# A change to a kernel

A Trainium2 kernel in raw Bass. Each change is traced through the code before it is run; then its result is given, and at the end why.

## The inputs

From the reference program:

~~~python
kernel_name = 'mk_gnn_preln_d2_gnn_r32_e39a25'
~~~

The reference program's inputs, by name, type and shape:

~~~text
x: float32 [3125, 128]
src: int32 [103125]
dst: int32 [103125]
edge_attr_64: float32 [103125, 64]
L0_gnn_W1: float32 [128, 256]
L0_gnn_a_src1: float32 [256]
L0_gnn_a_dst1: float32 [256]
L0_gnn_b1: float32 [256]
L0_gnn_W2: float32 [256, 128]
L0_gnn_a_src2: float32 [128]
L0_gnn_a_dst2: float32 [128]
L0_gnn_b2: float32 [128]
L1_gnn_W: float32 [128, 128]
L1_gnn_att_src: float32 [128]
L1_gnn_att_dst: float32 [128]
L1_gnn_bias: float32 [128]
L1_gnn_We: float32 [64, 128]
L1_gnn_be: float32 [128]
~~~

## The kernel

This version passes the check below. Parts that the changes do not touch are left out, as marked.

~~~python
from collections import namedtuple
from contextlib import ExitStack
import concourse.bass as bass
from concourse import mybir
def gat_stack_kernel(nc, x, edges, apart, W1, a_src1, a_dst1, b1, W2, a_src2, a_dst2, b2,
                     W3, a_src3, a_dst3, b3, out):
    fp32, bf16 = mybir.dt.float32, mybir.dt.bfloat16
    i32, u8, fp8 = mybir.dt.int32, mybir.dt.uint8, mybir.dt.float8e3
    ALU, ACT, AX = mybir.AluOpType, mybir.ActivationFunctionType, mybir.AxisListType
    MAX_OVER_PARTITIONS = bass.bass_isa.ReduceOp.max
    N, D = x.shape
    E = edges.shape[0]
    H1 = W1.shape[1]
    KH = H1 // 128
    P = 125
    T = N // P
    WQ = 5
    NW = N // WQ
    WC = T * WQ
    WG = NW // P
    TW = P // WQ
    SLOTS = 256
    REAL = SLOTS - WQ
    KC = SLOTS // 128
# ... lines 25 to 31 left out
    CD = CT * P
    CW = CD // WQ
    RING = 8
# ... lines 35 to 37 left out
    EX = EP + T
    U = 10
# ... lines 40 to 43 left out
    MAGIC = 12582912.0
    assert T * P == N and NW * WQ == N and WG * P == NW and EP * P == E and NS * SAMPLE == EP
    assert EX % U == 0 and WC == P
# ... lines 47 to 49 left out
    WMAX = 21
    COLS = 128
    OH = COLS * WMAX * KC
    SCRATCH = 13312
# ... lines 54 to 59 left out
    with ctx:
        def sb(name, shape, dt=fp32):
            return ctx.enter_context(nc.sbuf_tensor(name, shape, dt))
        def sem(name):
            return ctx.enter_context(nc.semaphore(name))
# ... lines 65 to 71 left out
        scratch = sb("scratch", [128, SCRATCH])
        edge_sb = sb("edge_sb", [P, EP, 2], i32)
        gathered = sb("gathered", [P, WG, SLOTS * 2], i32)
        gath4 = gathered[:, :, :].rearrange("p g (e c) -> p g e c", c=2)
        key_lo = sb("key_lo", [128, WG, P, KC], bf16)
        key_col = sb("key_col", [128, WG, P, KC], bf16)
# ... lines 78 to 95 left out
        win_base = sb("win_base", [P, WG])
        start_f = sb("start_f", [P, WG])
        start_i = sb("start_i", [P, WG], i32)
        covered = sb("covered", [P, 2])
# ... lines 100 to 108 left out
        mvc = sb("mvc", [P, CT, 2])
        rstd = sb("rstd", [P, T])
        nbias = sb("nbias", [P, T])
        numbers = sb("numbers", [P, P])
        neghalf = sb("neghalf", [P, T])
        ab = [sb(f"ab{L}", [P, T, 2]) for L in range(3)]
        ext = sb("ext", [P, 2])
        extg = [sb(f"extg{i}", [P, 2]) for i in range(2)]
        ext_all = sb("ext_all", [P, 2])
        wide_ext = [sb(f"wide_ext{i}", [P, 2]) for i in range(2)]
        spread = [sb(f"spread{i}", [P, 2]) for i in range(2)]
        within = sb("within", [P, 3])
        span = sb("span", [P, 3])
        a_neg = sb("a_neg", [P, T])
        a_leak = sb("a_leak", [P, T])
        tau_a = sb("tau_a", [P, 1])
        sigma = [sb(f"sigma{i}", [P, 1]) for i in range(2)]
        tau = [sb(f"tau{i}", [P, 1]) for i in range(2)]
        shift = [sb(f"shift{i}", [P, 1]) for i in range(2)]
        a_unit = [sb(f"a_unit{i}", [P, T]) for i in range(2)]
        b_low = [sb(f"b_low{i}", [P, T]) for i in range(2)]
        b_cut = [sb(f"b_cut{i}", [P, T]) for i in range(2)]
        b_rest = sb("b_rest", [P, T])
        g_row = [sb(f"g_row{i}", [P, T]) for i in range(2)]
        r_src = [sb(f"r_src{i}", [P, T]) for i in range(2)]
        r_neg = [sb(f"r_neg{i}", [P, T]) for i in range(2)]
        e_src = [sb(f"e_src{i}", [P, T]) for i in range(2)]
        back_of = [sb(f"back_of{i}", [P, T]) for i in range(2)]
        e_top = sb("e_top", [P, CT])
        uv = sb("uv", [P, 2, CT])
        back = sb("back", [P, CT])
        kappa = sb("kappa", [P, T])
        rz = sb("rz", [P, CT])
        featT0 = sb("featT0", [D, CT * P])
        ga = [gathered[:, :, :].rearrange("p g e -> p (g e)").bitcast(fp32)[:, i * CD:(i + 1) * CD] for i in range(2)]
        ext_rows = gathered[:, :, :].rearrange("p g e -> p (g e)").bitcast(fp32)[:, 2 * CD:2 * CD + 2 * P]
        sc_b = scratch[:, :].bitcast(bf16)
        win_dst = hA[:, :, :].rearrange("p t f -> p (t f)")[:, 0:NW]
        after_first = scratch[0:P, 0:NW]
        steps = scratch[0:P, NW:NW + NS + 1]
        step_up = scratch[0:P, 704:704 + P]
        below = scratch[0:P, 832:832 + WG * NS].rearrange("p (g k) -> p g k", g=WG)
# ... lines 151 to 156 stand in the diff
                   for i in range(2)]
        g_lo, g_col, g_hi, g_dst, g_win, g_shift = (scratch[0:P, i * EX:(i + 1) * EX] for i in range(6))
        g_at = 6 * EX
        g_iota = scratch[0:P, g_at:g_at + WQ * WC]
        g_plane = scratch[0:P, g_at + 640:g_at + 640 + WQ * WC]
        g_kept = scratch[0:P, g_at + 1280 + U * 3 * P:g_at + 1440 + U * 3 * P].bitcast(fp8)[:, 0:WQ * WC].rearrange(
            "p (t w q) -> p t w q", t=T, w=WQ)
        g_hot = scratch[0:P, g_at + 1280:g_at + 1280 + U * 3 * P].bitcast(bf16).rearrange(
            "p (u k c) -> p u k c", u=U, k=6)
        ring = [scratch[0:P, i * CD:(i + 1) * CD] for i in range(RING + 1)]
        slot = [ring[s % RING if s < T - 1 else RING] for s in range(T)]
        at = (RING + 1) * CD
        top_a = scratch[0:P, at:at + CD]
        rest_sb = scratch[0:P, at + CD:at + 2 * CD]
        side_b = rest_sb
        at += 2 * CD
        raw = scratch[0:P, at:at + CT * HW].rearrange("p (t f) -> p t f", f=HW)
        at += CT * HW
        agg = scratch[0:P, at:at + CT * D].rearrange("p (t f) -> p t f", f=D)
        at += CT * D
        gn = scratch[0:P, at:at + CT * D].rearrange("p (t f) -> p t f", f=D)
        at += CT * D
        featT = scratch[0:D, at:at + CD]
        at += CD
        h1T = scratch[:, at:at + KH * CD].rearrange("p (k n) -> p k n", k=KH)
        at += KH * CD
# ... lines 183 to 189 stand in the diff
        zk = ps[0:P, SMALL + 24:SMALL + 24 + 3 * CT].rearrange("p (i t) -> p i t", i=3)
        def tiles(at, n=CT, width=P, rows=P):
            return ps[0:rows, at:at + 128 * n].rearrange("p (t c) -> p t c", c=128)[:, :, 0:width]
        def acc_at(t):
            return 512 * (t // 3) + HW * (t % 3)
        ROWU, TOP1, TOP0, WORK, NEW = 1024, 1664, 2304, 3072, 3072
        ROWV = TOP1
        def work_at(i):
            return WORK + 128 * i
        def new_at(t):
            return NEW + 512 * (t // 3) + AW * (t % 3)
        acc3 = [ps[0:P, 0:3 * HW].rearrange("p (t f) -> p t f", f=HW),
                ps[0:P, 512:512 + 2 * HW].rearrange("p (t f) -> p t f", f=HW)]
        new3 = [ps[0:P, NEW:NEW + 3 * AW].rearrange("p (t f) -> p t f", f=AW),
                ps[0:P, NEW + 512:NEW + 512 + 2 * AW].rearrange("p (t f) -> p t f", f=AW)]
        PREP, VEC, CNT, COV = 2560, 2048, 3584, 3648
        DIF, KEYS0, KEYS_AT = 3072, (0, 512), (3584, 3584 + KC * P)
        G0T, AB0 = 3584, 3584 + 4 * P
        HALF = [(0, 12, 0), (12, WMAX, 2048)]
        LAST_AT = 3072
        IOTA = 1536
        iota_ps = ps[:, IOTA:IOTA + COLS * LANES // 2].bitcast(bf16).rearrange("p (c n) -> p c n", c=COLS)
        def place(t, j):
            return LAST_AT if j and t == NT - 1 else HALF[j][2]
        edges_in = sem("edges_in")
        x_in = sem("x_in")
        weights_in = sem("weights_in")
        consts = sem("consts")
        iota_ready = sem("iota_ready")
        iota_copied = sem("iota_copied")
        dve_consts = sem("dve_consts")
        before_ok = sem("before_ok")
        steps_ps = sem("steps_ps")
        steps_sb = sem("steps_sb")
        first_in = sem("first_in")
        before_sum = sem("before_sum")
        start_lin = sem("start_lin")
# ... lines 227 to 232 stand in the diff
        held_lin = sem("held_lin")
        general_ok = sem("general_ok")
        keys_T = sem("keys_T")
        keys_sb = sem("keys_sb")
        prep_T = sem("prep_T")
        prep_sb = sem("prep_sb")
        prep_v = sem("prep_v")
        prep_done = sem("prep_done")
        hots_ok = sem("hots_ok")
        half_ok = [sem("half0_ok"), sem("half1_ok")]
        half_out = [sem("half0_out"), sem("half1_out")]
        gen_lin = sem("gen_lin")
        gen_hots = sem("gen_hots")
        gen_mm = sem("gen_mm")
        gen_sum = sem("gen_sum")
        gen_kept = sem("gen_kept")
        gen_out = sem("gen_out")
        gen_over = sem("gen_over")
        gen_plane = sem("gen_plane")
        gen_stored = sem("gen_stored")
        counts_done = sem("counts_done")
        g0_ready = sem("g0_ready")
        g0_T = sem("g0_T")
        g0_sb = sem("g0_sb")
        ab0_ps = sem("ab0_ps")
        ab_ready = sem("ab_ready")
        h_ones = sem("h_ones")
        ext_lin = sem("ext_lin")
        ext_ready = sem("ext_ready")
        ext_out = sem("ext_out")
        ext_in = sem("ext_in")
        extg_ready = sem("extg_ready")
        scal_lin = sem("scal_lin")
        sig_ready = sem("sig_ready")
        unit_ready = sem("unit_ready")
        cut_ready = sem("cut_ready")
        back_low = sem("back_low")
        all_ready = sem("all_ready")
        within_lin = sem("within_lin")
        mode_ready = sem("mode_ready")
        b2_added = sem("b2_added")
# ... lines 274 to 389 left out
        def _(sp):
# ... lines 391 to 394 left out
            for k in range(KH):
                sp.dma_start(b1c[:, k:k + 1], b1[128 * k:128 * (k + 1)].unsqueeze(1)).then_inc(weights_in, 16)
            for i, a in enumerate((a_src1, a_dst1)):
                for k in range(KH):
                    sp.dma_start(av1[:, k, i:i + 1], a[128 * k:128 * (k + 1)].unsqueeze(1)).then_inc(weights_in, 16)
            for v, pair in ((av2, (a_src2, a_dst2)), (av3, (a_src3, a_dst3))):
                for i, a in enumerate(pair):
                    sp.dma_start(v[:, i:i + 1], a.unsqueeze(1)).then_inc(weights_in, 16)
            sp.dma_start(b2r[:, :], b2.unsqueeze(0).broadcast_to([P, D])).then_inc(weights_in, 16)
            sp.dma_start(b3r[:, :], b3.unsqueeze(0).broadcast_to([P, D])).then_inc(weights_in, 16)
            sp.wait_ge(first_in, 16)
            sp.dma_start(xr[:, :, :], x_v).then_inc(x_in, 16)
            sp.wait_ge(gather_in, 16 * (WG - 1))
# ... lines 408 to 417 left out
            def ga_load(q):
# ... lines 419 to 424 left out
                sp.dma_start(ga[q % 2], g_d[L, c * CD:(c + 1) * CD].unsqueeze(0).broadcast_to([P, CD])
# ... lines 426 to 429 left out
            def spread_extremes(e):
                sp.wait_ge(ext_out, 16 * (e + 1))
                sp.dma_start(ext_rows, ext_d[e, :].unsqueeze(0).broadcast_to([P, 2 * P])).then_inc(ext_in, 16)
# ... lines 433 to 466 left out
            def careful():
# ... lines 468 to 471 left out
                with sp.If(sp.value_load(general[0:1, 0:1], min_val=0, max_val=1)):
                    with sp.Fori(0, P) as b:
                        first = sp.snap(b * WQ * WQ)
                        sp.wait_ge(gen_plane, b + 1)
                        sp.dma_start(rest_d[:, :, bass.ds(first, WQ * WQ)],
# ... lines 477 to 483 left out
                                sp.wait_ge(rest_pe, (L * NC + c) * T + s + 1)
                                sp.dma_start(rest_sb, rest_d[:, bass.ds(tile, 1), bass.ds(first, CD)].rearrange(
                                    "p t d -> p (t d)")).then_inc(rest_in, 16)
                for c in range(NC):
                    sp.wait_ge(careful_y, c + 1)
                    sp.dma_start(out_v[:, c * CT:(c + 1) * CT, :], xr[:, c * CT:(c + 1) * CT, :]).then_inc(out_done, 16)
                sp.wait_ge(out_done, 16 * (2 * NC + 1))
            sp.wait_ge(mode_ready, 1)
            with sp.If(sp.value_load(slow[0:1, 0:1], min_val=0, max_val=1)):
                careful()
            sp.wait_ge(out_done, 16 * (NC + 1))
        @block.gpsimd
        def _(pool):
            g = nc.gpsimd
            g.iota(win_dst, [[WQ, NW]], 0, channel_multiplier=0,
                   allow_small_or_imprecise_dtypes=True).then_inc(consts, 1)
            g.iota(win_base[:, :], [[WQ * P, WG]], 0, channel_multiplier=WQ,
                   allow_small_or_imprecise_dtypes=True).then_inc(consts, 1)
            g.iota(gath4[:, :, REAL:SLOTS, :], [[WQ * P, WG], [1, WQ], [0, 2]], 0,
                   channel_multiplier=WQ).then_inc(consts, 1)
            g.memset(ident[:, :], 1.0).then_inc(consts, 1)
            pool.wait_ge(consts, 4)
            g.affine_select(out=ident[:, :], in_=ident[:, :], compare_op=ALU.is_equal, fill=0.0, base=0,
                            pattern=[[-1, 128]], channel_multiplier=1).then_inc(consts, 1)
            pool.wait_ge(consts, 5)
            g.affine_select(out=step_up, in_=ident[0:P, 0:P], compare_op=ALU.not_equal, fill=-1.0, base=1,
                            pattern=[[-1, P]], channel_multiplier=1).then_inc(consts, 1)
            g.memset(neghalf[:, :], -0.5).then_inc(consts, 1)
            g.iota(numbers[:, :], [[1, P]], 0, channel_multiplier=0,
                   allow_small_or_imprecise_dtypes=True).then_inc(consts, 1)
            g.iota(iota_t, [[1, COLS], [0, LANES]], 0, channel_multiplier=0,
                   allow_small_or_imprecise_dtypes=True).then_inc(iota_ready, 1)
            pool.wait_ge(consts, N_CONSTS)
            pool.wait_ge(starts_ok, 1)
            for i in range(WG):
                g.indirect_dma_start(gathered[:, i, 0:2 * REAL], None, edges,
                                     bass.IndirectOffsetOnAxis(ap=start_i[:, i:i + 1], axis=0)
                                     ).then_inc(gather_in if i else first_in, 16)
            def norm_scalars(S, var, mean, r, nb, half, n):
                g.tensor_scalar(r, var, EPS, None, ALU.add).then_inc(S.ln_pool, 1)
                pool.wait_ge(S.ln_pool, n + 1)
                g.tensor_tensor(r, r, half, ALU.pow).then_inc(S.ln_pool, 1)
# ... lines 526 to 531 stand in the diff
                most, least = extg[L % 2][:, 0:1], extg[L % 2][:, 1:2]
                high, low = wide_ext[L % 2][:, 0:1], wide_ext[L % 2][:, 1:2]
                width, margin = spread[L % 2][:, 0:1], spread[L % 2][:, 1:2]
                n = 5 * L
                pool.wait_ge(extg_ready, L + 1)
                g.tensor_tensor(width, most, least, ALU.add).then_inc(scal_lin, 1)
                g.tensor_scalar(sigma[L % 2][:, :], most, least, (1.0 - SLOPE) / 2, ALU.subtract,
                                ALU.mult).then_inc(scal_lin, 1)
                pool.wait_ge(scal_lin, n + 1)
                g.tensor_scalar(margin, width, 0.5 if L else 0.0, None, ALU.mult).then_inc(scal_lin, 1)
                pool.wait_ge(scal_lin, n + 3)
                g.tensor_scalar(wide_ext[L % 2][:, :], extg[L % 2][:, :], margin, None, ALU.add).then_inc(scal_lin, 1)
                pool.wait_ge(scal_lin, n + 4)
                g.tensor_scalar(tau_a[:, :], low, 0.3, None, ALU.mult).then_inc(scal_lin, 1)
                pool.wait_ge(scal_lin, n + 5)
                g.tensor_scalar(tau[L % 2][:, :], high, -0.7, tau_a[:, :], ALU.mult, ALU.add).then_inc(sig_ready, 1)
            def units(L, t0, t1):
                g.tensor_scalar(a_unit[L % 2][:, t0:t1], ab[L][:, t0:t1, 0], wide_ext[L % 2][:, 1:2], 1.0 / UNIT,
                                ALU.add, ALU.mult).then_inc(unit_ready, 1)
            def cuts(L, t0, t1):
                g.tensor_scalar(b_cut[L % 2][:, t0:t1], ab[L][:, t0:t1, 1], wide_ext[L % 2][:, 1:2], 1.0 - SLOPE,
                                ALU.min, ALU.mult).then_inc(cut_ready, 1)
            def backs(L, t0, t1, n):
                if t0 == 0:
                    pool.wait_ge(sig_ready, L + 1)
                    g.tensor_tensor(shift[L % 2][:, :], sigma[L % 2][:, :], tau[L % 2][:, :], ALU.add).then_inc(back_lin, 1)
                g.tensor_scalar(b_low[L % 2][:, t0:t1], ab[L][:, t0:t1, 1], wide_ext[L % 2][:, 1:2], None, ALU.subtract)
                pool.wait_ge(cut_ready, n + 1)
                g.tensor_tensor(b_rest[:, t0:t1], ab[L][:, t0:t1, 1], b_cut[L % 2][:, t0:t1],
                                ALU.subtract).then_inc(back_lin, 1)
                pool.wait_ge(back_lin, n + 1 + (L + 1))
                g.tensor_scalar(back_of[L % 2][:, t0:t1], b_rest[:, t0:t1], shift[L % 2][:, :], None,
                                ALU.subtract).then_inc(back_low, 1)
            def block_product(q, s):
                pool.wait_ge(rowmax_ok, pool_no(q, s) + 1)
                g.tensor_tensor(slot[s], slot[s], C5[:, q % NC, s, :], ALU.mult).then_inc(pool_done, 1)
            def scaled(S, q):
                pool.wait_ge(S.rz_ready, q + 1)
                pool.wait_ge(S.feat_T, min(q, NC))
                g.tensor_tensor(agg, raw[:, :, 0:D], rz[:, :].unsqueeze(2).broadcast_to([P, CT, D]),
                                ALU.mult).then_inc(S.raw_used, 1)
            def post(S, q, part, done):
                L, c = q // NC, q % NC
                xc = xr[:, c * CT:(c + 1) * CT, :]
                if L == 1 and part == 0:
# ... lines 577 to 585 left out
                elif part == 0:
                    scaled(S, q)
                elif part == 1:
                    pool.wait_ge(S.raw_used, q + 1)
                    g.tensor_tensor(xc, xc, agg, ALU.add).then_inc(S.res_lin, 1)
                else:
                    pool.wait_ge(S.res_lin, c + 1)
                    g.tensor_tensor(xc, xc, b3r[:, :].unsqueeze(1).broadcast_to([P, CT, D]),
                                    ALU.add).then_inc(done, 1)
            def scale_tiles(L, t0):
# ... lines 596 to 598 left out
                g.tensor_tensor(hB3[:, t0:t1, :], hA[:, t0:t1, :],
                                e_src[L % 2][:, t0:t1].unsqueeze(2).broadcast_to([P, CT, HW]),
                                ALU.mult).then_inc(y_scaled, 1)
            def last_bias():
                xc = xr[:, (NC - 1) * CT:T, :]
                pool.wait_ge(F.g_ready, NC)
                g.tensor_tensor(xc, xc, b3r[:, :].unsqueeze(1).broadcast_to([P, CT, D]), ALU.add).then_inc(b3_added, 1)
# ... lines 606 to 644 left out
            def careful():
# ... lines 646 to 650 left out
                g.tensor_tensor(xr[:, :, :], xr[:, :, :], b2r[:, :].unsqueeze(1).broadcast_to([P, T, D]),
                                ALU.add).then_inc(careful_b2, 1)
                pool.wait_ge(careful_b2, 1)
                for L in range(LAYERS):
                    pool.wait_ge(careful_ext, L + 1)
                    g.partition_all_reduce(extg[0][:, :], ext[:, :], P, MAX_OVER_PARTITIONS).then_inc(careful_extg, 1)
                    for c in range(NC):
                        for part in range((1, 2, 3)[L]):
                            post(K, L * NC + c, part, careful_y)
            pool.wait_ge(mode_ready, 1)
            with pool.If(pool.value_load(slow[0:1, 0:1], min_val=0, max_val=1)):
                careful()
        @block.vector
        def _(dve):
            v = nc.vector
            v.memset(ones_f[:, :], 1.0)
            v.memset(zeros[:, :], 0.0).then_inc(dve_consts, 1)
            v.memset(steps[:, NS:NS + 1], 1.0).then_inc(dve_consts, 1)
            dve.wait_ge(edges_in, 16)
            v.tensor_copy(sampled[:, :], sample_i[:, :]).then_inc(start_lin, 1)
            dve.wait_ge(start_lin, 1)
            dve.wait_ge(consts, N_CONSTS)
            v.tensor_scalar(after_first, win_dst, sampled[:, 0:1], None, ALU.is_gt).then_inc(before_ok, 1)
            dve.wait_ge(before_sum, 1)
            picked = ps[0:P, CNT:CNT + 32 * WG].rearrange("p (g k) -> p g k", g=WG)
            v.tensor_tensor(below, picked[:, :, 0:NS], win_base[:, :].unsqueeze(2).broadcast_to([P, WG, NS]),
                            ALU.is_lt).then_inc(start_lin, 1)
            dve.wait_ge(start_lin, 2)
            v.tensor_reduce(start_f[:, :], below, AX.X, ALU.add).then_inc(start_lin, 1)
            dve.wait_ge(start_lin, 3)
            v.scalar_tensor_tensor(start_f[:, :], picked[:, :, NS], float(NS), start_f[:, :], ALU.mult,
                                   ALU.add).then_inc(start_lin, 1)
            dve.wait_ge(start_lin, 4)
            v.tensor_scalar(start_f[:, :], start_f[:, :], float(SAMPLE), float(1 - SAMPLE - SAMPLE * NS),
                            ALU.mult, ALU.add).then_inc(start_lin, 1)
            dve.wait_ge(start_lin, 5)
            v.tensor_scalar(start_i[:, :], start_f[:, :], 0.0, float(E - REAL), ALU.max,
                            ALU.min).then_inc(starts_ok, 1)
            v.memset(hA[:, :, D:HW], 1.0).then_inc(h_ones, 1)
            def node_statistics():
                dve.wait_ge(x_in, 16)
                for t in range(T):
                    last = v.bn_stats(bn6[:, t, :], xr[:, t, :])
                last.then_inc(F.ln_lin, 1)
                dve.wait_ge(F.ln_lin, 1)
# ... lines 696 to 725 stand in the diff
                first, last_w = SPLIT[t % JT], SPLIT[t % JT + 1]
                w0, w1_ = 0, last_w - first
                if part is not None:
                    w0, w1_ = HALF[part][0], min(HALF[part][1], w1_)
                if t > 1 and w0 == 0:
                    dve.wait_ge(half_ok[1], t - 1)
                for n, (hot, key, m) in enumerate(((hot_lo[i], key_lo, COLS), (hot_col[i], key_col, P))):
                    if t % JT == 0:
                        dve.wait_ge(keys_sb, 2 * c + n + 1)
                    last = v.tensor_tensor(hot[:, w0:w1_, :, :],
                                           key[:, c, first + w0:first + w1_, :].unsqueeze(2).broadcast_to(
                                               [128, w1_ - w0, m, LANES]),
                                           iota_ps[:, 0:m, :].unsqueeze(1).broadcast_to([128, w1_ - w0, m, LANES]),
                                           ALU.is_equal)
                last.then_inc(hots_ok, 1)
# ... lines 741 to 748 stand in the diff
            def extremes(L, t0, t1, most=None):
                a = ab[L][:, t0:t1, 0]
                v.tensor_scalar(a_neg[:, t0:t1], a, -1.0, None, ALU.mult).then_inc(ext_lin, 1)
                return v.tensor_reduce(ext[:, 0:1] if most is None else most, a, AX.X, ALU.max)
            def extremes_early(L):
                if L:
                    dve.wait_ge(F.new_sb, (L - 1) * NC + EARLY_TILES // CT)
                    dve.wait_ge(ext_out, 16 * (2 * L - 1))
                else:
                    dve.wait_ge(ab_ready, len(FEATS))
                t1 = EARLY_TILES if L else T
                extremes(L, 0, t1)
                dve.wait_ge(ext_lin, EXT_NO[L])
                v.tensor_reduce(ext[:, 1:2], a_neg[:, 0:t1], AX.X, ALU.max).then_inc(ext_ready, 1)
            def extremes_late(L):
                dve.wait_ge(F.new_sb, L * NC)
                dve.wait_ge(ext_out, 16 * 2 * L)
                last = extremes(L, EARLY_TILES, T, most_held[:, 1:2] if L == 1 else None)
                if L == 1:
                    last.then_inc(held_lin, 1)
                    dve.wait_ge(held_ok, NC)
                    v.tensor_reduce(most_held[:, 0:1], held[:, :], AX.X, ALU.max).then_inc(held_lin, 1)
                    dve.wait_ge(held_lin, 2)
                    v.scalar_tensor_tensor(ext[:, 0:1], most_held[:, 0:1], BIG, most_held[:, 1:2], ALU.add, ALU.max)
                dve.wait_ge(ext_lin, EXT_NO[L] + 1)
                v.tensor_reduce(ext[:, 1:2], a_neg[:, EARLY_TILES:T], AX.X, ALU.max).then_inc(ext_ready, 1)
            def over_nodes(e, into, done):
                dve.wait_ge(ext_in, 16 * (e + 1))
                v.tensor_reduce(into[:, :], ext_rows.rearrange("p (n i) -> p i n", i=2), AX.X, ALU.max).then_inc(done, 1)
            def first_scalars():
                most, least = extg[0][:, 0:1], extg[0][:, 1:2]
                high, low = wide_ext[0][:, 0:1], wide_ext[0][:, 1:2]
                dve.wait_ge(extg_ready, 1)
                v.tensor_tensor(spread[0][:, 0:1], most, least, ALU.add).then_inc(scal_lin, 1)
                v.tensor_scalar(sigma[0][:, :], most, least, (1.0 - SLOPE) / 2, ALU.subtract,
                                ALU.mult).then_inc(scal_lin, 1)
                v.tensor_copy(wide_ext[0][:, :], extg[0][:, :]).then_inc(scal_lin, 2)
                dve.wait_ge(scal_lin, 4)
                v.tensor_scalar(tau_a[:, :], low, 0.3, None, ALU.mult).then_inc(scal_lin, 1)
                v.tensor_scalar(b_cut[0][:, :], ab[0][:, :, 1], low, 1.0 - SLOPE, ALU.min, ALU.mult).then_inc(cut_ready, 1)
                v.tensor_scalar(a_unit[0][:, :], ab[0][:, :, 0], low, 1.0 / UNIT, ALU.add,
# ... lines 790 to 792 left out
            def set_mode(L):
                width, ok = spread[L % 2][:, 0:1], within[:, 0:1]
                if L:
                    dve.wait_ge(all_ready, L)
                    if L == 1:
# ... lines 798 to 800 left out
                        v.tensor_scalar(general[0:1, 0:1], counts_fit[:, :], 0.0, None, ALU.is_equal).then_inc(general_ok, 1)
                    for i in range(2):
                        dve.wait_ge(within_lin, 3 * L - 2 + i)
                        v.tensor_scalar(ok, ext_all[:, i:i + 1], wide_ext[L % 2][:, i:i + 1], ok, ALU.is_le,
                                        ALU.mult).then_inc(within_lin, 1)
                    dve.wait_ge(within_lin, 3 * L)
                    v.tensor_scalar(ok, width, SPAN_LIMIT / 2, ok, ALU.is_le, ALU.mult).then_inc(within_lin, 1)
                else:
                    dve.wait_ge(sig_ready, 1)
                    v.tensor_scalar(ok, width, SPAN_LIMIT, covers[:, :], ALU.is_le, ALU.mult).then_inc(within_lin, 1)
                if L == LAYERS - 1:
                    dve.wait_ge(within_lin, 3 * L + 1)
                    dve.wait_ge(general_ok, 2)
                    v.tensor_scalar(slow[:, :], within[0:1, 0:1], 0.0, None, ALU.is_equal).then_inc(mode_ready, 1)
# ... lines 815 to 845 left out
            def maxima(S, q, part, scale, low):
                tc = slice(q % NC * CT, (q % NC + 1) * CT)
                if part == 0:
                    dve.wait_ge(S.top_T, q + 1)
                    v.tensor_reduce(mu[:, :], tiles(WORK), AX.X, ALU.max).then_inc(S.top_max, 1)
                elif part == 1:
# ... lines 852 to 854 left out
                elif part == 2:
# ... lines 856 to 864 left out
            def fast_maxima(q, part):
                L, c = q // NC, q % NC
                if part == 1:
                    dve.wait_ge(back_low, LINES[L, 0 if L == 0 or c < EARLY_TILES // CT else EARLY_TILES])
                if part < 3:
                    maxima(F, q, part, UNIT, b_low[L % 2])
                else:
                    back_factor(q)
            def sums_inverse(S, q, part):
                z, r = zk[:, 1, :] if q // NC == LAYERS - 1 else zk[:, 0, :], zk[:, 2, :]
                scale = kappa[:, q % NC * CT:(q % NC + 1) * CT]
                if part == 0:
# ... lines 877 to 881 left out
                elif part == 1:
# ... lines 883 to 921 left out
            def chunk(q):
                L, c = q // NC, q % NC
                for s in range(T):
# ... lines 925 to 933 left out
                    if q:
                        at_ = post_at(q)
                        for part in range(4):
                            if at_.chain[part] == s:
                                fast_maxima(q - 1, part)
                        if s == at_.z[0]:
                            dve.wait_ge(kappa_ready, q)
                        for part in range(3):
                            if s == at_.z[part]:
                                sums_inverse(F, q - 1, part)
# ... lines 944 to 967 left out
            def last_result():
                q = Q - 1
                for part in range(4):
                    fast_maxima(q, part)
# ... lines 972 to 1006 left out
            def general_counts():
                dve.wait_ge(general_ok, 2)
                dve.wait_ge(edges_in, 32)
                with dve.If(dve.value_load(general[0:1, 0:1], min_val=0, max_val=1)):
# ... lines 1011 to 1018 left out
                    for t in range(T):
                        then(v.tensor_scalar(g_lo[:, EP + t:EP + t + 1], win_base[:, 0:1], 1.0 / WQ, float(P * t),
                                             ALU.mult, ALU.add))
                    then(v.tensor_scalar(g_lo[:, EP:EX], g_lo[:, EP:EX], MAGIC, MAGIC, ALU.add, ALU.subtract))
                    then(v.tensor_copy(g_dst[:, EP:EX], g_lo[:, EP:EX]))
                    then(v.tensor_scalar(g_hi, g_lo, 1.0 / P, -0.5 + 0.5 / P, ALU.mult, ALU.add))
                    then(v.tensor_scalar(g_hi, g_hi, MAGIC, MAGIC, ALU.add, ALU.subtract))
                    then(v.scalar_tensor_tensor(g_lo, g_hi, -float(P), g_lo, ALU.mult, ALU.add))
                    then(v.tensor_scalar(g_win, g_dst, 1.0 / WQ, -0.5 + 0.5 / WQ, ALU.mult, ALU.add))
                    then(v.tensor_scalar(g_win, g_win, MAGIC, MAGIC, ALU.add, ALU.subtract))
                    then(v.scalar_tensor_tensor(g_col, g_hi, float(WQ), g_dst, ALU.mult, ALU.add))
                    then(v.scalar_tensor_tensor(g_col, g_win, float(WC - WQ), g_col, ALU.mult, ALU.add))
                    for w in range(WQ):
                        then(v.tensor_scalar(g_iota[:, WC * w:WC * (w + 1)], numbers[:, :], float(WC * w), None,
                                             ALU.add))
                    then(v.tensor_copy(g_shift, g_col))
                    HAND = EX // U
                    for part in range(NC):
                        with dve.Fori(0, T) as j:
                            b = dve.snap(j + part * T)
                            with dve.Fori(0, HAND) as i:
                                dve.wait_ge(gen_mm, b * HAND + i + 1)
                                for u in range(U):
                                    e = bass.ds(i * U + u, 1)
                                    v.tensor_scalar(g_hot[:, u, 0, :], g_iota[:, 0:P], g_lo[:, e], None, ALU.is_equal)
                                    last = v.tensor_scalar(g_hot[:, u, 1:6, :].rearrange("p k c -> p (k c)"), g_iota,
                                                           g_shift[:, e], None, ALU.is_equal)
# ... lines 1046 to 1048 left out
                            for w in range(WQ):
                                last = v.tensor_scalar(
                                    g_plane.rearrange("p (t w q) -> p t w q", t=T, w=WQ)[:, :, w, :],
                                    ps[0:P, 128 * w:128 * w + WC].rearrange("p (t q) -> p t q", q=WQ),
                                    float(CAP), float(CAP), ALU.max, ALU.subtract)
# ... lines 1054 to 1056 left out
                            for w in range(WQ):
                                last = v.tensor_scalar(
                                    g_kept[:, :, w, :], ps[0:P, 128 * w:128 * w + WC].rearrange("p (t q) -> p t q", q=WQ),
                                    float(CAP), HALVED, ALU.min, ALU.mult, saturate=False)
                            last.then_inc(gen_kept, 1)
                            dve.wait_ge(gen_kept, b + 1)
                            v.tensor_scalar(C5.bitcast(u8)[:, part, :, bass.ds(j * WQ * WQ, WQ * WQ)],
                                            g_kept.rearrange("p t w q -> p t (w q)").bitcast(u8), 1.0, None, ALU.mult)
                            v.tensor_scalar(g_shift, g_shift, -float(WQ * WC), None, ALU.add).then_inc(gen_out, 1)
# ... lines 1066 to 1077 left out
            def careful_scalars(L):
# ... lines 1079 to 1083 left out
                v.tensor_reduce(ext[:, 0:1], a, AX.X, ALU.max)
                v.tensor_scalar(a_leak[:, :], a, SLOPE, None, ALU.mult)
                dve.wait_ge(careful_lin, 4 * L + 1)
                v.tensor_reduce(ext[:, 1:2], a_neg[:, :], AX.X, ALU.max).then_inc(careful_ext, 1)
# ... lines 1088 to 1090 left out
                v.tensor_scalar(b_low[0][:, :], b, least, None, ALU.subtract)
# ... lines 1092 to 1106 left out
            def careful_chunk(q):
# ... lines 1108 to 1112 left out
                for part in range(3):
                    maxima(K, q, part, span[:, 1:2], b_low[0])
# ... lines 1115 to 1117 left out
                v.tensor_tensor(uv[:, 0, :], b, m_top[:, :], ALU.subtract)
                v.scalar_tensor_tensor(uv[:, 1, :], b, SLOPE, m_top[:, :], ALU.mult, ALU.subtract).then_inc(uv_ready, 1)
# ... lines 1120 to 1153 left out
        def _(act):
# ... lines 1155 to 1184 left out
            def counts_out(t, i):
# ... lines 1186 to 1188 left out
                rows = slice((first + w0) * WQ, (first + w1_) * WQ)
                a_.activation(C5[:, c, :, rows].rearrange("p t (w q) -> p t w q", q=WQ),
                              tiles(place(t, i), w1_ - w0).rearrange("p w (t q) -> p t w q", q=WQ),
# ... lines 1192 to 1398 left out
                        act.wait_ge(K.new_sb, L * NC)
                        act.wait_ge(K.pe_done, L * NC * T)
                    a_.activation(hB3[:, :, :], hA[:, :, :], ACT.Copy).then_inc(h_copied, 1)
                    for c in range(NC):
                        careful_chunk(L * NC + c)
                    careful_sums(L * NC + NC - 1)
                    for s in range(T):
                        after_sums(K, L * NC + NC - 1, CAREFUL[L], s)
            act.wait_ge(mode_ready, 1)
            with act.If(act.value_load(slow[0:1, 0:1], min_val=0, max_val=1)):
                careful()
        @block.tensor
        def _(pe):
            mm, tr = nc.tensor.matmul, nc.tensor.transpose
            pe.wait_ge(start_lin, 1)
            pe.wait_ge(consts, N_CONSTS)
            mm(ps[0:P, DIF:DIF + NS], step_up, sampled[:, :], start=True, stop=True).then_inc(steps_ps, 1)
            pe.wait_ge(before_ok, 1)
            pe.wait_ge(steps_sb, 1)
            for g in range(WG):
                last = mm(ps[0:P, CNT + 32 * g:CNT + 32 * g + NS + 1], after_first[:, P * g:P * (g + 1)], steps,
                          start=True, stop=True)
            last.then_inc(before_sum, 1)
            for i, key in enumerate((k_lo, k_hi)):
                pe.wait_ge(keys_ok, i + 1)
                for k in range(KC):
                    n = KEYS0[i] + 128 * k
                    last = tr(ps[0:128, n:n + P], key[:, 0, 128 * k:128 * (k + 1)], ident[0:P, 0:P])
                last.then_inc(keys_T, 1)
            pe.wait_ge(weights_in, 16 * N_WEIGHTS)
            pe.wait_ge(consts, N_CONSTS)
            for k in range(KH):
                tr(ps[:, PREP + 128 * k:PREP + 128 * (k + 1)], w1[:, 128 * k:128 * (k + 1)], ident[:, :])
            for k in range(KH):
                tr(ps[:, PREP + 256 + 128 * k:PREP + 384 + 128 * k], w2[:, k, 0:D], ident[:, :])
            tr(ps[:, PREP + 512:PREP + 640], w3[:, 0:D], ident[:, :]).then_inc(prep_T, 1)
            pe.wait_ge(prep_sb, 1)
            for k in range(KH):
                mm(ps[:, VEC:VEC + 2], w1T[:, k, :], av1[:, k, :], start=(k == 0), stop=(k == KH - 1))
            for k in range(KH):
                mm(ps[:, VEC + 2 + 2 * k:VEC + 4 + 2 * k], w2T[:, k, :], av2[:, :], start=True, stop=True)
# ... lines 1440 to 1452 stand in the diff
                    for k in range(KC):
                        n = KEYS_AT[i] + P * k
                        last = tr(ps[0:128, n:n + P], key[:, g, 128 * k:128 * (k + 1)], ident[0:P, 0:P])
                    last.then_inc(keys_T, 1)
            def features(r):
                t0, t1 = FEATS[r]
                pe.wait_ge(g0_ready, r + 1)
                pe.wait_ge(keys_sb, 2 * (1 + sum(1 for c in range(NC - 1) if c * JT + KEYS_TILE < FEAT_AT[r])))
                if r:
                    pe.wait_ge(ab_ready, r)
                for t in range(t0, t1):
                    n = G0T + P * (t - t0)
                    last = tr(ps[0:D, n:n + P], hA[:, t, 0:D], ident[0:P, 0:P])
                last.then_inc(g0_T, 1)
            def attention_terms(r):
                t0, t1 = FEATS[r]
                pe.wait_ge(g0_sb, r + 1)
                for t in range(t1 - t0):
                    last = mm(ps[0:P, AB0 + 2 * t:AB0 + 2 * t + 2], featT0[:, P * t:P * (t + 1)], w1v[:, :],
                              start=True, stop=True)
                last.then_inc(ab0_ps, 1)
            def count(t, by_halves=False):
                i, n = t % 2, SPLIT[t % JT + 1] - SPLIT[t % JT]
                for j, (w0, w1_, _) in enumerate(HALF):
                    at_ = place(t, j)
                    if j == 1 and t in FEAT_AT:
                        attention_terms(FEAT_AT.index(t))
                    if j == 0 or by_halves:
                        pe.wait_ge(hots_ok, t + 1 + j)
                    pe.wait_ge(half_out[j], t + 1)
                    for w in range(w0, min(w1_, n)):
                        o = at_ + 128 * (w - w0)
                        for k in range(KC):
                            last = mm(ps[0:128, o:o + WC], hot_lo[i][:, w, :, k], hot_col[i][:, w, :, k],
                                      start=(k == 0), stop=(k == KC - 1))
                    last.then_inc(half_ok[j], 1)
            pe.wait_ge(keys_sb, 2)
            for t in range(NT):
                c, j = t // JT, t % JT
                if t == KEYS_TILE:
                    sum_covered()
# ... lines 1494 to 1505 left out
            def fast_rows(q):
# ... lines 1507 to 1513 left out
                for t in range(CT):
                    if t == CT - 1 and q:
                        pe.wait_ge(F.top_done, q * (T + 1))
                    last = tr(ps[0:P, ROWU + 128 * t:ROWU + 128 * t + P],
                              g_row[L % 2][:, c * CT + t:c * CT + t + 1].broadcast_to([P, P]), ident[0:P, 0:P])
# ... lines 1519 to 1621 left out
            def general_counts():
                pe.wait_ge(general_ok, 2)
                with pe.If(pe.value_load(general[0:1, 0:1], min_val=0, max_val=1)):
                    HAND = EX // U
                    pe.wait_ge(half_out[0], NT + 1)
                    pe.wait_ge(half_out[1], NT + 1)
                    with pe.Fori(0, P) as b:
# ... lines 1629 to 1631 left out
                        with pe.Fori(0, HAND) as i:
                            pe.wait_ge(gen_hots, b * HAND + i + 1)
                            for u in range(U):
                                for w in range(WQ):
# ... lines 1636 to 1641 left out
            def careful_rows(q):
# ... lines 1643 to 1645 left out
                for i, at_ in enumerate((ROWU, ROWV)):
                    for t in range(CT):
                        last = tr(ps[0:P, at_ + 128 * t:at_ + 128 * t + P],
                                  uv[:, i, t:t + 1].broadcast_to([P, P]), ident[0:P, 0:P])
# ... lines 1650 to 1690 left out
def kernel(**inputs):
# ... lines 1692 to 1695 left out
    arrays = {
        "x": inputs["x"],
        "edges": np.stack([inputs["src"], inputs["dst"]], axis=1),
        "apart": inputs["dst"].reshape(125, 25, 33).transpose(2, 0, 1),
# ... lines 1700 to 1714 left out
~~~

## The check

Each version is built for the chip and then run in the instruction-level simulator with its race detector on. The run must end, and the outputs must be finite and agree with the reference within bounds. A version can fail by a data race, a semaphore race, a deadlock, NaN or inf, wrong values, a read of memory that it has not written, or a refusal by the build. The simulator fills memory that was never written with NaN and refuses most reads of bytes that still belong to an earlier tile. The race detector takes semaphore waits and drains, with what follows from them, as order. Queue order serves between TensorE's matmuls and transposes, except in the row-tile case below; on another engine it does not order a compute instruction's write after an earlier compute instruction's read, whatever the distance. It also counts as data races, when nothing orders them, two engines on one PSUM bank and 32-partition quadrant, reads included; two matmuls from different row tiles of one tiling mode into one bank and quadrant; and two Pool instructions in which different Q7 cores both read or both write the same 16 partitions, the cores being counted from each operand's start partition. A wait on an engine's compute instruction covers its earlier compute instructions. Most reads of SBUF or PSUM bytes last written under another tensor's name are refused, padding included.

## Change 1, to the kernel above

~~~diff
--- before.py
+++ after.py
@@ -151,6 +151,7 @@
         src_i, dst_i = gath4[:, :, :, 0], gath4[:, :, :, 1]
         k_lo, k_dl = (gathered[:, :, :].bitcast(fp32).rearrange("p g (e c) -> p g e c", c=2)[:, :, :, i] for i in range(2))
         NSL = WG * SLOTS
+        k_tmp = scratch[0:P, 2 * OH:2 * OH + NSL].rearrange("p (g e) -> p g e", g=WG)
         k_hi, k_ok = (hB[0:P, 512 + i * NSL:512 + (i + 1) * NSL].rearrange("p (g e) -> p g e", g=WG) for i in range(2))
         hot_lo = [sc_b[:, 2 * i * OH:(2 * i + 1) * OH].rearrange("p (g c n) -> p g c n", c=COLS, n=LANES) for i in range(2)]
         hot_col = [sc_b[:, (2 * i + 1) * OH:(2 * i + 1) * OH + P * WMAX * KC].rearrange("p (g c n) -> p g c n", c=P, n=LANES)
@@ -183,7 +184,7 @@
         side = scratch[0:P, at:at + CD]
         side_c = scratch[0:P, at + CD:at + 2 * CD]
         at += 2 * CD
-        assert at <= SCRATCH and g_at + 1440 + U * 3 * P <= SCRATCH and 2 * OH <= SCRATCH
+        assert at <= SCRATCH and g_at + 1440 + U * 3 * P <= SCRATCH and 2 * OH + NSL <= SCRATCH
         ps = ctx.enter_context(nc.psum_tensor("ps", [128, 8 * 512], fp32))
         SMALL = 2944
         mu, e_same, m_top = (ps[0:P, SMALL + 8 * i:SMALL + 8 * i + CT] for i in range(3))
@@ -227,6 +228,11 @@
         starts_ok = sem("starts_ok")
         gather_in = sem("gather_in")
         keys_ok = sem("keys_ok")
+        key_lin = sem("key_lin")
+        clamp_ok = sem("clamp_ok")
+        covered_ok = sem("covered_ok")
+        late_ok = sem("late_ok")
+        inside_ok = sem("inside_ok")
         covered_sum = sem("covered_sum")
         flag_ok = sem("flag_ok")
         held_ok = sem("held_ok")
@@ -526,6 +532,33 @@
                 g.tensor_scalar(nb, mean, -1.0, None, ALU.mult).then_inc(S.ln_pool, 1)
                 pool.wait_ge(S.ln_pool, n + 3)
                 g.tensor_tensor(nb, nb, r, ALU.mult).then_inc(S.ln_ready, 1)
+            def late_keys():
+                hi, lo, dl, ok, tmp, src, dst = (plane[:, 1:WG, :] for plane in (k_hi, k_lo, k_dl, k_ok, k_tmp, src_i, dst_i))
+                pool.wait_ge(gather_in, 16 * (WG - 1))
+                g.tensor_copy(dl, dst).then_inc(key_lin, 1)
+                g.tensor_copy(lo, src).then_inc(key_lin, 1)
+                pool.wait_ge(key_lin, 1)
+                g.tensor_tensor(dl, dl, win_base[:, 1:WG].unsqueeze(2).broadcast_to([P, WG - 1, SLOTS]),
+                                ALU.subtract).then_inc(key_lin, 1)
+                pool.wait_ge(key_lin, 2)
+                g.tensor_scalar(hi, lo, 1.0 / P, -0.5 + 0.5 / P, ALU.mult, ALU.add).then_inc(key_lin, 1)
+                pool.wait_ge(key_lin, 3)
+                g.tensor_scalar(ok, dl, float(WQ - 1), 0.0, ALU.min, ALU.max).then_inc(clamp_ok, 1)
+                pool.wait_ge(key_lin, 4)
+                g.tensor_scalar(hi, hi, MAGIC, None, ALU.add).then_inc(key_lin, 1)
+                pool.wait_ge(key_lin, 5)
+                g.tensor_scalar(hi, hi, -MAGIC, None, ALU.add).then_inc(key_lin, 1)
+                pool.wait_ge(key_lin, 6)
+                g.tensor_scalar(tmp, hi, -float(P), None, ALU.mult).then_inc(key_lin, 1)
+                g.tensor_scalar(hi, hi, float(WQ), 1.0, ALU.mult, ALU.add).then_inc(key_lin, 1)
+                pool.wait_ge(key_lin, 7)
+                g.tensor_tensor(lo, lo, tmp, ALU.add).then_inc(late_ok, 1)
+                pool.wait_ge(key_lin, 8)
+                g.tensor_tensor(hi, hi, dl, ALU.add).then_inc(key_lin, 1)
+                pool.wait_ge(key_lin, 9)
+                pool.wait_ge(inside_ok, 1)
+                g.tensor_tensor(hi, hi, ok, ALU.mult).then_inc(late_ok, 1)
+            late_keys()
             pool.wait_ge(F.ln_stats, 1)
             norm_scalars(F, mv[:, :, 1], mv[:, :, 0], rstd[:, :], nbias[:, :], neghalf[:, :], 0)
             def scalars(L):
@@ -696,30 +729,34 @@
                 for t in range(T):
                     last = v.bn_aggr(mv[:, t, :], bn6[:, t, :])
                 last.then_inc(F.ln_stats, 1)
-            def keys(g0, g1):
-                part, n = min(g0, 1), 5 + 6 * min(g0, 1)
-                hi, lo, dl, ok, src, dst = (plane[:, g0:g1, :] for plane in (k_hi, k_lo, k_dl, k_ok, src_i, dst_i))
+            def first_keys():
+                hi, lo, dl, ok, src, dst = (plane[:, 0, :] for plane in (k_hi, k_lo, k_dl, k_ok, src_i, dst_i))
                 v.tensor_scalar(hi, src, 1.0 / P, -0.5 + 0.5 / P, ALU.mult, ALU.add).then_inc(start_lin, 1)
-                v.tensor_tensor(dl, dst, win_base[:, g0:g1].unsqueeze(2).broadcast_to([P, g1 - g0, SLOTS]),
-                                ALU.subtract).then_inc(start_lin, 1)
-                dve.wait_ge(start_lin, n + 1)
+                v.tensor_scalar(dl, dst, win_base[:, 0:1], None, ALU.subtract).then_inc(start_lin, 1)
+                dve.wait_ge(start_lin, 6)
                 v.tensor_scalar(hi, hi, MAGIC, MAGIC, ALU.add, ALU.subtract).then_inc(start_lin, 1)
-                dve.wait_ge(start_lin, n + 2)
+                dve.wait_ge(start_lin, 7)
                 v.tensor_scalar(ok, dl, 0.0, None, ALU.is_ge).then_inc(start_lin, 1)
-                dve.wait_ge(start_lin, n + 3)
+                dve.wait_ge(start_lin, 8)
                 v.scalar_tensor_tensor(lo, hi, -float(P), src, ALU.mult, ALU.add).then_inc(keys_ok, 1)
-                dve.wait_ge(start_lin, n + 4)
+                dve.wait_ge(start_lin, 9)
                 v.scalar_tensor_tensor(ok, dl, float(WQ - 1), ok, ALU.is_le, ALU.mult).then_inc(start_lin, 1)
-                dve.wait_ge(keys_ok, 3 * part + 1)
+                dve.wait_ge(keys_ok, 1)
                 v.scalar_tensor_tensor(hi, hi, float(WQ), dl, ALU.mult, ALU.add).then_inc(start_lin, 1)
-                dve.wait_ge(start_lin, n + 6)
+                dve.wait_ge(start_lin, 11)
                 v.scalar_tensor_tensor(hi, hi, 1.0, ok, ALU.add, ALU.mult).then_inc(keys_ok, 1)
-                v.tensor_reduce(covered[:, part:part + 1], ok, AX.XY, ALU.add).then_inc(keys_ok, 1)
+                v.tensor_reduce(covered[:, 0:1], ok, AX.X, ALU.add).then_inc(covered_ok, 1)
+            def late_inside():
+                ok, dl = k_ok[:, 1:WG, :], k_dl[:, 1:WG, :]
+                dve.wait_ge(clamp_ok, 1)
+                v.tensor_tensor(ok, ok, dl, ALU.is_equal).then_inc(inside_ok, 1)
+                dve.wait_ge(inside_ok, 1)
+                v.tensor_reduce(covered[:, 1:2], ok, AX.XY, ALU.add).then_inc(covered_ok, 1)
             dve.wait_ge(iota_ready, 1)
             v.tensor_copy(ps[:, IOTA:IOTA + COLS * LANES // 2],
                           hB[:, 0:COLS * LANES // 2]).then_inc(iota_copied, 1)
             dve.wait_ge(first_in, 16)
-            keys(0, 1)
+            first_keys()
             dve.wait_ge(iota_copied, 1)
             def one_hots(t, part=None):
                 c, i = t // JT, t % 2
@@ -741,8 +778,7 @@
             for t in range(KEYS_TILE):
                 one_hots(t)
             node_statistics()
-            dve.wait_ge(gather_in, 16 * (WG - 1))
-            keys(1, WG)
+            late_inside()
             one_hots(KEYS_TILE)
             dve.wait_ge(covered_sum, 1)
             v.tensor_scalar(covers[:, :], ps[0:P, COV:COV + 1], float(E + N), None, ALU.is_equal).then_inc(flag_ok, 1)
@@ -1440,13 +1476,14 @@
             mm(ps[:, VEC + 6:VEC + 8], w3T[:, :], av3[:, :], start=True, stop=True).then_inc(prep_v, 1)
             pe.wait_ge(prep_done, 1)
             def sum_covered():
-                pe.wait_ge(keys_ok, 6)
+                pe.wait_ge(covered_ok, 2)
                 mm(ps[0:P, COV:COV + 1], ones_f[:, :], covered[:, 0:1], start=True, stop=False)
                 mm(ps[0:P, COV:COV + 1], ones_f[:, :], covered[:, 1:2], start=False, stop=True).then_inc(covered_sum, 1)
             def rounds_before(t):
                 return sum(1 for f in FEAT_AT if f < t)
             def transpose_keys(g, t):
                 pe.wait_ge(flag_ok, 1)
+                pe.wait_ge(late_ok, 2)
                 if rounds_before(t):
                     pe.wait_ge(ab_ready, rounds_before(t))
                 for i, key in enumerate((k_lo, k_hi)):
~~~

### Trace

1. The hunks in order:
 - `k_tmp` is added over `scratch[0:P, 2*OH:2*OH+NSL]`.
 - The scratch assertion gains `NSL`.
 - Semaphores `key_lin`, `clamp_ok`, `covered_ok`, `late_ok`, `inside_ok` are added.
 - Pool gains `late_keys()` before `norm_scalars`, working on groups 1..WG-1 of `k_hi`, `k_lo`, `k_dl`, `k_ok`, `k_tmp`.
 - On Vector, `keys(g0, g1)` becomes `first_keys()` for group 0, plus `late_inside()`. `covered` now counts on `covered_ok`.
 - Vector loses its gather wait and `keys(1, WG)`, and calls `late_inside()` instead.
 - TensorE's `sum_covered` waits `covered_ok` 2, and `transpose_keys` also waits `late_ok` 2.

2. Sizes. `WC == P` gives T = 25, so N = 3125, NW = 625, WG = 5 and NSL = 1280. OH = 128·21·2 = 5376, so `k_tmp` is fp32 columns 10752..12031, below 13312. `hot_col[1]` starts at bf16 3·OH = 16128 and takes 125·42 = 5250, ending at 21378, which is fp32 column 10689. The one-hots do not touch `k_tmp`. The early users `after_first`, `steps`, `step_up` and `below` sit under column 2000. The space closes.

3. Operands. All late operands are SBUF, none is PSUM, so Pool may take them. Of the two memories, the Trainium skill's GPSIMD page bars only PSUM. The operations used are copy, add, subtract, mult, min and max. `k_tmp` is written by the tmp instruction before `lo + tmp` reads it under the name `scratch`.

4. First-group semaphores. Before `first_keys`, `start_lin` is 5. The `hi` and `dl` instructions make 6 and 7, the MAGIC step 8, `is_ge` 9. The wait for 6 covers the first `hi`, 7 covers `dl`, 8 covers MAGIC before `lo` reads `hi`, and 9 covers `ok`. The second `ok` makes 10. `wait_ge(keys_ok, 1)` then stands before `hi` is rewritten. That rewrite does not read `lo`, so this wait orders the write behind the `lo` instruction's read of `hi`. `hi` makes 11, the wait for 11 follows, and `keys_ok` reaches 2. The PE waits for 1 and 2 match.

5. Late keys on Pool, start. `gather_in` reaches 16·4 = 64 and is waited for. `dl <- dst` makes `key_lin` 1 and `lo <- src` makes 2. They are different interleaved words, so no overlap. Wait 1, then the `dl` subtraction makes 3. Wait 2, then `hi` from `lo` makes 4. Wait 3, then `ok` from `dl` raises `clamp_ok`. Wait 4, then `hi + MAGIC` makes 5. Wait 5, then `hi - MAGIC` makes 6. Each read after a write is covered.

6. Late keys, middle. After `pool.wait_ge(key_lin, 6)` come two neighbours:
 `g.tensor_scalar(tmp, hi, -float(P), None, ALU.mult).then_inc(key_lin, 1)`
 `g.tensor_scalar(hi, hi, float(WQ), 1.0, ALU.mult, ALU.add).then_inc(key_lin, 1)`
 The first reads `hi` and raises 7; the second writes the same `hi` words and raises 8. Is anything between them? The wait for 7 comes only after the second has been issued. The last wait before the write, value 6, covers the MAGIC subtraction and not the tmp read. The write to `hB[0:P, 512+256 .. 512+1280)` therefore follows an earlier Pool read with no wait in between. The check states that outside TensorE, queue order does not order a write after an earlier read, at any distance.

7. Could another engine close that pair? `clamp_ok` is raised before the tmp instruction, and Pool waits for no Vector answer until `inside_ok`, further down. Nothing printed stands between the two. The pair is met unconditionally, since `late_keys()` is called outside any If. On silicon each core works its own partitions of each instruction in turn, so the values would probably be right, but the detector's rule does not accept that as order.

8. Late keys, end. Wait 7 covers `tmp`; `lo + tmp` raises `late_ok` to 1, and its write of `lo` follows the read in the `hi` instruction, covered by wait 4. Wait 8, then `hi + dl` makes 9. Wait 9 and `inside_ok` 1, then `hi * ok` makes `late_ok` 2. The Vector `ok` rewrite waits `clamp_ok` 1, which covers Pool's write of `ok` and its earlier write of `dl`. `ok` is not written again in the printed part of the chain.

9. Values. `ok` is clamp(dl, 0, 4) compared with `dl`, equal exactly when 0 ≤ dl ≤ 4, as before. `hi` becomes (hi·5 + 1 + dl)·ok, the same as (hi·5 + dl + 1)·ok. `lo` is src − 125·hi. The MAGIC rounding in two fp32 writes gives the same integer. No wrong value appears.

10. Deadlock. Vector issues `node_statistics` before `late_inside`, with no need of Pool. Pool reaches `clamp_ok` after its own gathers, and Vector then raises `inside_ok`. `covered_ok` reaches 2 from Vector alone. `transpose_keys` needs `late_ok` 2, which depends on neither TensorE nor the later norm. No cycle appears. Left-out lines may reuse `scratch` or `hB`, but `late_ok` 2 reaches TensorE before the late transposes and everything after them.

11. Weighing. Sizes, values, semaphore counts and liveness all hold. The one fault is the unordered write of `hi` behind the tmp read on Pool, present on every schedule and reached early. The forecast is that the race detector reports a data race on the late groups of `k_hi` in `hB`.

Verdict before the run: it fails with a data race (chance of passing: 5 in 100).

### Result

The version passed the check. It also gave the right result on a Trainium2 chip.

## Why change 1 passed

A near version failed with a semaphore race:

~~~text
SemaphoreRace: Pool (I-378) increments semaphore 115:keys_ok from 2 to 3 and is not ordered after DVE (I-1207)'s wait for it >= 1, which can be met by DVE (I-1203) (incremented it to 1) and also by this update: on hardware the wait may pass after either.
~~~

From that version to this one:

~~~diff
--- before.py
+++ after.py
@@ -232,4 +232,5 @@
         clamp_ok = sem("clamp_ok")
         covered_ok = sem("covered_ok")
+        late_ok = sem("late_ok")
         inside_ok = sem("inside_ok")
         covered_sum = sem("covered_sum")
@@ -552,10 +553,10 @@
                 g.tensor_scalar(hi, hi, float(WQ), 1.0, ALU.mult, ALU.add).then_inc(key_lin, 1)
                 pool.wait_ge(key_lin, 7)
-                g.tensor_tensor(lo, lo, tmp, ALU.add).then_inc(keys_ok, 1)
+                g.tensor_tensor(lo, lo, tmp, ALU.add).then_inc(late_ok, 1)
                 pool.wait_ge(key_lin, 8)
                 g.tensor_tensor(hi, hi, dl, ALU.add).then_inc(key_lin, 1)
                 pool.wait_ge(key_lin, 9)
                 pool.wait_ge(inside_ok, 1)
-                g.tensor_tensor(hi, hi, ok, ALU.mult).then_inc(keys_ok, 1)
+                g.tensor_tensor(hi, hi, ok, ALU.mult).then_inc(late_ok, 1)
             late_keys()
             pool.wait_ge(F.ln_stats, 1)
@@ -1483,5 +1484,5 @@
             def transpose_keys(g, t):
                 pe.wait_ge(flag_ok, 1)
-                pe.wait_ge(keys_ok, 4)
+                pe.wait_ge(late_ok, 2)
                 if rounds_before(t):
                     pe.wait_ge(ab_ready, rounds_before(t))
~~~

The easiest place to break was the completion signal for the late keys, now that Pool makes them. Vector still waits on its own signal in `first_keys`: `dve.wait_ge(keys_ok, 1)`. Inside `late_keys`, Pool waits only for `gather_in` and its own chain before finishing `lo`. Its earlier wait on Vector, `starts_ok`, is met before `first_keys`, so nothing printed orders it after that Vector wait or after the increment which that wait counts.

In the near version Pool's `g.tensor_tensor(lo, lo, tmp, ALU.add)` incremented `keys_ok`. The message names Pool I-378 raising it from 2 to 3, able to meet the wait for >= 1 that DVE I-1203 was meant to meet. A passed wait would then not prove that Vector's `lo` had read `hi`. That rule comes from the message.

Here Pool raises only `late_ok`, to 1 and 2, and TensorE takes `pe.wait_ge(late_ok, 2)`. `keys_ok` has Vector's two increments only. In the printed lines, `key_lin` and `clamp_ok` are raised by Pool alone, `covered_ok` and `inside_ok` by Vector alone.

The read of `hi` into `tmp` and the next rewrite of `hi` have no wait between them, yet the run passed. On the chip, by the GPSIMD page, a core starts its share of the next instruction only after finishing its share of this one. Both operands use the same partitions, so the same core handles both. No message shows why the detector did not report the pair.

The trace in hindsight. The forecast was wrong. Steps 6 and 7 quote `g.tensor_scalar(tmp, hi, -float(P), None, ALU.mult)` and the following `g.tensor_scalar(hi, hi, float(WQ), 1.0, ALU.mult, ALU.add)`, and find correctly that no wait divides them. They then took the check's sentence on writes after reads as decisive for Pool. The run shows this pair was not reported; exactly why is not shown. Step 7 itself noted the per-core order and set it aside, as the check's sentence asks.

No step asked whether Pool could increment a semaphore on which Vector waits for a lower value. Steps 4 and 8 counted `keys_ok` and `late_ok` but did not say why they must be separate. The printed `wait_ge(keys_ok, 1)` and Pool's independent start show it.

Step 6 also gives the late `hi` range correctly as columns 768 to 1791 of `hB`. Step 11's forecast that the race detector reports a data race is false.

Step 10 reaches the right end, no cycle, by false independence claims. `late_ok` 2 does depend on TensorE: Pool's gathers wait for `starts_ok`, which Vector raises only after TensorE's `before_sum`. `node_statistics` waits for `x_in`, whose load waits for Pool's first gather through `first_in`, and the second `covered_ok` needs Pool's `clamp_ok`. None of these waits leads back to `late_ok` in the printed lines.

To carry over. When part of a chain moves to another engine, check for each semaphore whether the new engine's increment could meet a lower wait of the old one. For a rewrite right after a read on Pool, put a wait or an explicit drain between them; the same partitions and cores are not accepted as order by the detector's rule.
